# A change to a kernel

A Trainium2 kernel in raw Bass. Each change is traced through the code before it is run; then its result is given, and at the end why.

## The inputs

From the reference program:

~~~python
kernel_name = 'mk_recurrent_d2_jaxref_r8_dbd1b8'
~~~

The reference program's inputs, by name, type and shape:

~~~text
L0_attn_hidden_states: float32 [8, 256, 256]
L0_attn_wq: float32 [256, 256]
L0_attn_bq: float32 [256]
L0_attn_wk: float32 [256, 256]
L0_attn_bk: float32 [256]
L0_attn_wv: float32 [256, 256]
L0_attn_bv: float32 [256]
L0_attn_wo: float32 [256, 256]
L0_attn_bo: float32 [256]
L0_ffn_Wr: float32 [8, 256]
L0_ffn_Wg: float32 [8, 176, 256]
L0_ffn_Wu: float32 [8, 176, 256]
L0_ffn_Wd: float32 [8, 256, 176]
L0_ffn_Wsg: float32 [352, 256]
L0_ffn_Wsu: float32 [352, 256]
L0_ffn_Wsd: float32 [256, 352]
L1_attn_Wq: float32 [2048, 256]
L1_attn_Wk: float32 [2048, 256]
L1_attn_Wv: float32 [2048, 256]
L1_attn_Wg: float32 [2048, 256]
L1_attn_Wo: float32 [256, 2048]
L1_attn_Ws1: float32 [16, 256]
L1_attn_Ws2: float32 [1024, 16]
L1_attn_bs2: float32 [1024]
L1_attn_g_norm_weight: float32 [128]
L1_ffn_rg_w: float32 [16, 256]
L1_ffn_ru_w: float32 [16, 256]
L1_ffn_extra_scale: float32 [16]
L1_ffn_extra_bias: float32 [16]
L1_ffn_Wg: float32 [16, 176, 256]
L1_ffn_Wu: float32 [16, 176, 256]
L1_ffn_Wd: float32 [16, 256, 176]
L1_ffn_Sg: float32 [352, 256]
L1_ffn_Su: float32 [352, 256]
L1_ffn_Sd: float32 [256, 352]
~~~

## The kernel

This version passes the check below. Parts that the changes do not touch are left out, as marked.

~~~python
from contextlib import ExitStack
import numpy as np
import concourse.bass as bass
from concourse import mybir
F32 = mybir.dt.float32
BF16 = mybir.dt.bfloat16
F32R = mybir.dt.float32r
ALU = mybir.AluOpType
ACT = mybir.ActivationFunctionType
AX = mybir.AxisListType
P = 128
BATCH, SEQ, D = 8, 256, 256
TOK = BATCH * SEQ
KC = D // P
TILES = TOK // P
CH = 512
TURNS = TOK // CH
CT = CH // P
ST = SEQ // P
EPS = 1e-5
NEG = -1.0e30
NH0, HD0 = 32, 8
HPQ = 4
PAIRS = NH0 // 2
SLOTS = 2 * PAIRS
# ... lines 26 to 31 stand in the diff
HW = KC * (DK + DK + 2 * DK)
HALF = DK // 2
R1 = 16
SCALE1 = DK ** -0.5
CLAMP = 32.0
PAIR1 = NH1 // 2
RG = 32
RS = 3 * RG
GUW = 2 * F0
EW = KC * GUW + 2 * D
FS_CHUNKS = -(-FS0 // P)
SW = 2 * KC * FS0 + FS_CHUNKS * D
NB0 = TOK * K0 // P + E0 - 1
NB1 = TOK * K1 // P + E1 - 1
BEHIND = 6
LATE = TILES - BEHIND + 1
assert F0 == F1 and FS0 == FS1
RINGX, RINGY, RINGS = 4, 3, 4
RINGT = 4
HCOLS = FS_CHUNKS * P
W0SH = 0
W0Q = W0SH + SW
W0F = W0Q + 4 * KC * D
W1O = NH1 * HW
WCOLS = W1O + NH1 * D
W0V = W1O
W0S = W0F
assert W0V + HPQ * CT * D <= WCOLS and W0F + E0 * EW <= (NH1 - 2) * HW and E1 * EW <= WCOLS
def w1_head(h):
    return (NH1 - 1 - h) * HW
class Count:
    def __init__(self, sem, per, base=0):
        self.sem, self.per, self.base = sem, per, base
    def at(self, turn, n):
        return turn * self.per + (self.base + n)
def build(nc, A, out, phases=3):
    with ExitStack() as ctx:
        def sb(name, shape, dt=F32):
            return ctx.enter_context(nc.sbuf_tensor(name, shape, dt))
        def sem(name):
            return ctx.enter_context(nc.semaphore(name))
        def count(name, per):
            return Count(sem(name), per)
        ps = ctx.enter_context(nc.psum_tensor("ps", [P, 8, 512], F32))
        x_res = sb("x_res", [P, TILES, D])
        weights = sb("weights", [P, WCOLS])
# ... lines 78 to 81 left out
        block_row, first_row = sb("block_row", [P, NB1]), sb("first_row", [P, E1])
        cols = sb("cols", [P, 16])
        bqs = sb("bqs", [P, KC])
        router0 = sb("router0", [P, KC, E0])
        lower0 = sb("lower0", [P, E0 * E0])
# ... lines 87 to 93 left out
        causal = weights[:, W0S + NH1 * M:W0S + NH1 * M + P]
# ... lines 95 to 98 left out
        LEFT = (nc.sbuf_bytes_remaining // 4) - 8
# ... lines 100 to 102 left out
        work = sb("work", [P, LEFT])
        S_AT = LEFT - KC * TOK
        room = {"attention": S_AT, "blocks": S_AT, "stay": S_AT, "slots": S_AT, "experts": S_AT, "route1": LEFT}
        used = {"attention": 0, "blocks": 0, "stay": 0, "slots": SPLIT1, "experts": 0, "route1": S_AT}
# ... lines 107 to 125 left out
        f0_loaded = sem("f0_loaded")
# ... lines 127 to 205 left out
        used["blocks"] = BLOCKS_AT
        NORM0_WORDS = KC * CH + CT * 10
        xb = carve("blocks", RINGX, D)
        yb = carve("blocks", RINGY, D)
        xbT = carve("blocks", 2, 2 * D)
        out_thb = carve("blocks", 2, D)
        h_pad = carve("blocks", 2, HCOLS)
        hbT = carve("blocks", 2, HCOLS)
        th_b = carve("blocks", 2, FS0)
        used["stay"] = max(used["attention"] + NORM0_WORDS, used["blocks"])
# ... lines 216 to 219 left out
        S = work[:, S_AT:LEFT].rearrange("p (c d) -> p c d", c=TILES)
        v0 = weights[:, W0V:W0V + HPQ * CT * D].rearrange("p (j c d) -> p j c d", j=HPQ, c=CT)
        bias_wide = oT0[:, :, 0:P]
        xn_late, xT_late = S[:, 2:2 + TILES - LATE, :], S[:, 8:10, :]
# ... lines 224 to 229 left out
        scores_done = count("scores_done", HEADS2)
# ... lines 231 to 237 left out
        s0_done, s0_ready = count("s0_done", 2), count("s0_ready", 2)
        lg0_done, lg0_copied = count("logits0_done", 1), count("logits0_copied", 1)
        bias_done0, bias_ready0 = sem("out_bias_done"), sem("out_bias_ready")
        xg_zeroed, s_zeroed = sem("xg_zeroed"), sem("s_zeroed")
        class Route:
            def __init__(self, name, experts, top, blocks, words, lower, loop, keep, before=None):
                self.E, self.top, self.NB, self.words, self.lower = experts, top, blocks, words, lower
# ... lines 245 to 260 left out
                used[loop] = max(used[loop], at + blocks * E)
                self.cube = work[:, at:at + blocks * E].rearrange("p (b e) -> p b e", e=E)
# ... lines 263 to 265 left out
                self.blocks, self.start, self.end = carve(loop, E), carve(loop, E), carve(loop, E)
                self.owner = carve(loop, blocks)
                self.coef = carve(keep, top, TILES)
                self.index = carve(keep, top, TILES, dt=mybir.dt.int32)
                self.expert = carve(keep, blocks, dt=mybir.dt.int32)
# ... lines 271 to 350 left out
            def dve_counts(self, dve):
                self.step(dve, dve.tensor_scalar(self.count, self.pos[:, TILES, :], 1.0 / P, (P - 1) / (2.0 * P),
                                                 ALU.mult, ALU.add))
                self.step(dve, dve.tensor_scalar(self.end, self.count, 8388608.0, None, ALU.add))
                self.step(dve, dve.tensor_scalar(self.blocks, self.end, 8388608.0, None, ALU.subtract))
            def dve_starts(self, dve):
                E = self.E
                cube = self.hot[:, 0:E, :]
                low = self.lower[:, :].rearrange("p (e f) -> p e f", e=E)
                self.step(dve, dve.tensor_tensor(cube, low, self.blocks.unsqueeze(1).broadcast_to([P, E, E]), ALU.mult))
                self.step(dve, dve.tensor_reduce(self.start, cube, AX.X, ALU.add))
                self.step(dve, dve.tensor_tensor(self.end, self.start, self.blocks, ALU.add))
            def dve_ranks(self, dve):
                rank = self.pos[:, 0:TILES, :]
                self.step(dve, dve.scalar_tensor_tensor(rank, self.start.unsqueeze(1).broadcast_to([P, TILES, self.E]), float(P),
                                                        rank, ALU.mult, ALU.add))
            def dve_place(self, dve, k):
                rank = self.pos[:, 0:TILES, :]
                self.step(dve, dve.tensor_tensor(self.hot, self.sel[:, k, :, :], rank, ALU.mult))
                self.step(dve, dve.tensor_reduce(self.at[:, k, :], self.hot, AX.X, ALU.add))
            def dve_index(self, dve):
                dve.tensor_copy(self.index, self.at).then_inc(self.slots_ready.sem, 1)
            def dve_slots_of(self, dve, bank):
                self.dve_take_ranks(dve, bank)
                self.dve_counts(dve)
                self.dve_starts(dve)
                self.dve_ranks(dve)
                for k in range(self.top):
                    self.dve_place(dve, k)
                self.dve_index(dve)
            def dve_owners(self, dve):
                E, NB = self.E, self.NB
                cube = self.cube
                dve.wait_ge(self.slots_ready.sem, self.slots_ready.at(0, 1))
                self.step(dve, dve.tensor_tensor(cube, block_row[:, 0:NB].unsqueeze(2).broadcast_to([P, NB, E]),
                                                 self.end.unsqueeze(1).broadcast_to([P, NB, E]), ALU.is_ge))
                self.step(dve, dve.tensor_reduce(self.owner, cube, AX.X, ALU.add))
                dve.tensor_scalar(self.expert, self.owner, float(E - 1), float(self.words), ALU.min, ALU.mult)\
                   .then_inc(self.blocks_ready.sem, 1)
            def pool_scatter(self, pool, rows, c, k, src, done=None):
                pool.indirect_dma_start(out=rows, out_offset=bass.IndirectOffsetOnAxis(ap=self.index[:, k, c:c + 1], axis=0),
                                        in_=src, in_offset=None).then_inc(done or self.scattered.sem, 16)
            def at_all(self):
                return 16 * TILES * self.top
        route0 = Route("layer0", E0, K0, NB0, EW, lower0, "stay", "stay")
        xg0 = nc.dram_tensor("xg0", (NB0 * P, D), F32, kind="Internal").ap()
        yg0 = nc.dram_tensor("yg0", (NB0 * P, D), F32, kind="Internal").ap()
# ... lines 398 to 404 stand in the diff
        xb_loaded = [sem(f"xb_loaded{n}") for n in range(RINGX)]
        y_stored = [sem(f"y_stored{n}") for n in range(RINGY)]
        yk_loaded = [sem(f"yk_loaded{n}") for n in range(2)]
        h_cleared = sem("h_cleared")
        z_step, z_ready, out_th_ready, z_gated, z_mixed, x1_ready = (
            sem(n) for n in ("z_step", "z_ready", "out_th_ready", "z_gated", "z_mixed", "x1_ready"))
        ln_stats, ln_mean, ln_rstd = (carve("stay", *n) for n in ((2, 6), (TILES, 2), (TILES, 2)))
        ln_step, ln_ready, ln_pow, xn1_ready = sem("ln_step"), sem("ln_ready"), sem("ln_pow"), sem("xn1_ready")
        lg1_done, lg1_copied, lg1_gated = sem("lg1_done"), sem("lg1_copied"), sem("lg1_gated")
        def w0(which, kc, a, b):
            at = W0Q + (which * KC + kc) * D
            return weights[:, at + a:at + b]
        def pair_of(s):
            w = s % PAIRS
            return s // PAIRS, w // (PAIRS // 2), (w % (PAIRS // 2)) // 2, (2 * (w % 2), 2 * (w % 2) + 1)
        def head_of(n):
            bb, mt, j, rows = pair_of(n // 2)
            return mt * (NH0 // KC) + rows[n % 2] * HPQ + j
        def pe_queries_keys(pe, t, mt):
            xT = norm0.xT
            if mt == 0:
                pe.wait_ge(norm0.xT_ready.sem, norm0.xT_ready.at(t, KC))
            for which, bank, done in ((0, 2 + mt, q_done), (1, 4 + mt, k_done)):
                for kc in range(KC):
                    last = pe.matmul(ps[:, bank, :], w0(which, kc, mt * P, (mt + 1) * P), xT[:, kc, :],
                                     start=kc == 0, stop=kc == KC - 1)
                last.then_inc(done.sem, 1)
        def pe_attention0(pe, t):
            xT = norm0.xT
            rows7 = ps[:, 7, :]
            def values(half):
                for c in range(2 * half, 2 * half + 2):
                    for kc in range(KC):
                        last = pe.matmul(ps[:, 6 + half, (c % 2) * D:(c % 2 + 1) * D], xT[:, kc, c * P:(c + 1) * P],
                                         w0(2, kc, 0, D), start=kc == 0, stop=kc == KC - 1)
                last.then_inc(v_done.sem, 1)
            def logits(turn):
                for c in range(CT):
                    for kc in range(KC):
                        last = pe.matmul(rows7[:, c * E0:(c + 1) * E0], xT[:, kc, c * P:(c + 1) * P], router0[:, kc, :],
                                         start=kc == 0, stop=kc == KC - 1)
                last.then_inc(lg0_done.sem, 1)
            def bias_row():
                pe.wait_ge(bias_ready0, 1)
                for kc in range(KC):
                    last = pe.matmul(rows7[:, D:2 * D], bias_wide[:, kc, :], w0(3, kc, 0, D), start=kc == 0, stop=kc == KC - 1)
                last.then_inc(bias_done0, 1)
            def beside(s):
# ... lines 453 to 464 left out
                if t == TURNS - 2 and s == 22:
                    pe.wait_ge(o_copied.sem, o_copied.at(t, 1))
                    route0.pe_rank(pe, 6)
                if t < TURNS - 1:
# ... lines 469 to 481 left out
            def scores(s):
                bb, mt, j, rows = pair_of(s)
# ... lines 484 to 491 left out
                heads = [(2 * (s % 2) + hh, qT[32 * r:32 * r + 32, mt, :], kTm[32 * r:32 * r + 32, j, mt, :])
                         for hh, r in enumerate(rows)]
# ... lines 494 to 498 left out
                for bank, q, k in heads:
                    pe.matmul(ps[:, bank, P:BLK], ident_b[:, :], causal_b[:, :], start=False, stop=True,
                              skip_group_check=True).then_inc(scores_done.sem, 1)
# ... lines 502 to 511 left out
            def pv(s):
# ... lines 513 to 515 left out
                if s == PAIRS:
                    if t == 0:
                        pe.wait_ge(bias_ready0, 2)
                    if t < TURNS - 1:
# ... lines 520 to 540 left out
            def project(bb):
                pe.wait_ge(o_ready.sem, o_ready.at(t, bb + 1))
                if t == TURNS - 2 and bb == 0:
# ... lines 544 to 560 left out
            if t < TURNS - 1:
# ... lines 562 to 564 left out
            if t < TURNS - 1:
# ... lines 566 to 568 left out
        def act_attention0(act, t):
# ... lines 570 to 579 left out
            def logits(turn):
                act.wait_ge(lg0_done.sem, lg0_done.at(turn, 1))
                act.copy(route0.logits[:, turn * CT:(turn + 1) * CT, :].rearrange("p c e -> p (c e)"), ps[:, 7, 0:CT * E0])\
# ... lines 583 to 590 left out
            for s in range(SLOTS + LAG):
# ... lines 592 to 609 left out
                if t < TURNS - 1:
# ... lines 611 to 616 left out
                if t == TURNS - 2 and s == 15:
# ... lines 618 to 621 left out
            if t < TURNS - 1:
                queries(t + 1, 0)
                queries(t + 1, 1)
        def dve_attention0(dve, t):
# ... lines 626 to 648 left out
            def keep_out(bb):
                at = t * CT + ST * bb
                dve.wait_ge(s0_done.sem, s0_done.at(t, bb + 1))
                dve.tensor_tensor(S[:, at:at + ST, :], ps[:, 6 + bb, :].rearrange("p (c d) -> p c d", c=ST),
                                  out_bias[:, :].unsqueeze(1).broadcast_to([P, ST, D]), ALU.add).then_inc(s0_ready.sem, 1)
            def x_next(c, n):
                return x_res[:, (t + 1) * CT + c:(t + 1) * CT + c + n, :]
            def beside(s):
                if t == 0 and s == 13:
                    dve.wait_ge(bias_done0, 1)
                    dve.tensor_tensor(out_bias[:, :], ps[:, 7, D:2 * D], out_bias[:, :], ALU.add).then_inc(bias_ready0, 1)
                if t < TURNS - 1:
                    if s == 1:
                        norm0.dve_stats(dve, t + 1, x_next)
                    if s == 3:
                        norm0.dve_scale(dve, t + 1, x_next)
                if t == TURNS - 2:
                    if s == 13:
                        dve.wait_ge(lg0_copied.sem, lg0_copied.at(t + 1, 1))
                        route0.dve_shift(dve, route0.logits, route0.left)
                    if s == 16:
                        route0.dve_softmax(dve)
                    if s == 17:
                        route0.dve_select(dve, 0)
                    if s == 19:
                        route0.dve_select(dve, 1)
                    if s == 20:
                        route0.dve_mask(dve)
                    if s == 24:
                        route0.dve_slots_of(dve, 6)
                    if s == 27:
                        route0.dve_owners(dve)
            if t == 0:
                keys(0, 0)
                keys(0, 1)
            for s in range(SLOTS + LAG):
                if s < SLOTS:
                    b = 2 * (s % 2)
                    sc = ps[:, b:b + 2, :]
                    dve.wait_ge(scores_done.sem, scores_done.at(t, 2 * s + 2))
                    dve.tensor_reduce(nmax[:, s % RING, 0, :], sc[:, :, SEQ:BLK], AX.X, ALU.max, negate=True)\
                       .then_inc(max_ready.sem, 1)
                    dve.tensor_reduce(nmax[:, s % RING, 1, :], sc[:, :, 0:SEQ], AX.X, ALU.max, negate=True)\
                       .then_inc(max_ready.sem, 1)
                if s >= LAG:
                    copy_probs(s - LAG)
                beside(s)
                if s == PAIRS + LAG:
                    inverse(0)
                if s == SLOTS:
                    inverse(1)
            normalise(0)
# ... lines 701 to 707 stand in the diff
            if t < TURNS - 1:
                keys(t + 1, 1)
        def pe_blocks0(pe):
            offset = {}
            def expert_of(b):
                if b == 0:
                    pe.wait_ge(route0.blocks_ready.sem, route0.blocks_ready.at(0, 1))
                offset[b] = pe.value_load(route0.expert[0:1, b:b + 1], min_val=0, max_val=(E0 - 1) * EW)
            def turn_x(n):
                m = n - NB0 - BEHIND
                if n < NB0:
                    pe.wait_ge(xb_loaded[n % RINGX], 16 * (n // RINGX + 1))
                if n >= 2:
                    pe.wait_ge(x_copied, n - 1)
                if m >= 2:
                    pe.wait_ge(lg1_copied, m - 1)
                if n < UNITS:
                    src = xb[:, n % RINGX, :] if n < NB0 else XN[:, n - NB0, :]
                    for kc in range(KC):
                        last = pe.transpose(ps[:, n % 2, kc * P:(kc + 1) * P], src[:, kc * P:(kc + 1) * P], ident[:, :])
                if m >= 0:
                    pe.wait_ge(xn1_ready, m + 1)
                    for kc in range(KC):
                        last = pe.transpose(ps[:, n % 2, D + kc * P:D + (kc + 1) * P], XN[:, m, kc * P:(kc + 1) * P], ident[:, :])
                last.then_inc(x_turned, 1)
            def logits1(n):
                if n < NB0 + BEHIND:
                    return
                pe.wait_ge(x_copied, n + 1)
                for kc in range(KC):
                    last = pe.matmul(ps[:, n % 2, 0:2 * E1], xbT[:, n % 2, D + kc * P:D + (kc + 1) * P], router1[:, kc, :],
                                     start=kc == 0, stop=kc == KC - 1)
                last.then_inc(lg1_done, 1)
            def gate_up(b):
                pe.wait_ge(x_copied, b + 1)
                if b >= 2:
                    pe.wait_ge(h_ready, b - 1)
                for kc in range(KC):
                    last = pe.matmul(ps[:, 2 + b % 2, 0:GUW], xbT[:, b % 2, kc * P:(kc + 1) * P],
                                     experts0[:, bass.ds(offset[b] + kc * GUW, GUW)], start=kc == 0, stop=kc == KC - 1)
                last.then_inc(gu_done, 1)
            def turn_h(n, chunks):
                pe.wait_ge(h_ready, n + 1)
                if n >= 2:
                    pe.wait_ge(hT_copied, n - 1)
                for f in range(chunks):
                    last = pe.transpose(ps[:, 4 + n % 2, f * P:(f + 1) * P], h_pad[:, n % 2, f * P:(f + 1) * P], ident[:, :])
                last.then_inc(h_turned, 1)
            def down(b):
# ... lines 757 to 760 left out
                pe.matmul(ps[:, 6 + b % 2, 0:D], hbT[:, b % 2, 0:P], experts0[:, bass.ds(offset[b] + at, D)],
                          start=True, stop=False)
                pe.matmul(ps[:, 6 + b % 2, 0:D], hbT[:, b % 2, P:2 * P], experts0[:, bass.ds(offset[b] + (at + D), D)],
                          start=False, stop=True).then_inc(y_done, 1)
            def shared_gate_up(n):
                pe.wait_ge(x_copied, n + 1)
                pe.wait_ge(h_ready, n)
                for which in range(2):
                    for kc in range(KC):
                        at = (2 * kc + which) * FS0
                        last = pe.matmul(ps[:, 2 + which, 0:FS0], xbT[:, n % 2, kc * P:(kc + 1) * P], shared0[:, at:at + FS0],
                                         start=kc == 0, stop=kc == KC - 1)
                last.then_inc(gu_done, 1)
            def shared_down(n):
                pe.wait_ge(hT_copied, n + 1)
                pe.wait_ge(y_copied, n - 1)
                for f in range(FS_CHUNKS):
                    at = 2 * KC * FS0 + f * D
                    last = pe.matmul(ps[:, 6 + n % 2, 0:D], hbT[:, n % 2, f * P:(f + 1) * P], shared0[:, at:at + D],
# ... lines 780 to 906 left out
        def dve_blocks0(dve):
            def hidden(n, width):
# ... lines 909 to 912 left out
                if n == 0:
                    dve.wait_ge(h_cleared, 1)
# ... lines 915 to 1006 left out
        def pool_blocks0(pool):
            def mix(c):
                pool.wait_ge(z_gated, c + 1)
                z = zb[:, c % RINGY, :]
                pool.tensor_tensor(z, z, S[:, c, :], ALU.mult).then_inc(z_mixed, 1)
# ... lines 1012 to 1027 left out
            pool.wait_ge(s0_ready.sem, s0_ready.at(TURNS - 1, 2))
# ... lines 1029 to 1070 left out
        route1 = Route("layer1", E1, K1, NB1, EW, lower1, "route1", "keep1", route0)
        xg1 = nc.dram_tensor("xg1", (NB1 * P, D), F32, kind="Internal").ap()
        yg1 = nc.dram_tensor("yg1", (NB1 * P, D), F32, kind="Internal").ap()
# ... lines 1074 to 1096 left out
        def w1(h, at, n):
            at += w1_head(h % NH1)
            return weights[:, at:at + n]
# ... lines 1100 to 1108 left out
        def pe_slots(pe, t, part, beside=False):
# ... lines 1110 to 1167 left out
            def scores1(pp):
# ... lines 1169 to 1172 left out
                for keys, queries, at in ((slice(0, P), slice(0, SEQ), slice(0, SEQ)),
                                          (slice(P, SEQ), slice(P, SEQ), slice(SEQ, BLK))):
                    for half in range(2):
                        for hh in range(2):
                            rows = slice(HALF * hh, HALF * hh + HALF)
                            last = pe.matmul(ps[:, 4 + hh, at], k[rows, half, keys], q[rows, half, queries],
# ... lines 1179 to 1209 left out
            def project(pp):
# ... lines 1211 to 1214 left out
                for hh in range(2):
                    h = 2 * pp + hh
                    for c in range(ST):
                        last = pe.matmul(ps[:, 7, c * D:(c + 1) * D], ogT[:, hh, c * P:(c + 1) * P],
                                         weights[:, W1O + h * D:W1O + (h + 1) * D], start=h == 0 and c == 0,
# ... lines 1220 to 1288 left out
        def act_slots(act, t, part, beside=False):
# ... lines 1290 to 1384 left out
            act.copy(S[:, bass.ds(t * ST, ST), :], ps[:, 7, :].rearrange("p (c d) -> p c d", c=ST)).then_inc(s1_kept.sem, 1)
        def dve_slots(dve, t, x_next, part, beside=None):
# ... lines 1387 to 1406 left out
            def lower_s1(turn, bank=0):
                dve.wait_ge(s1_upper.sem, s1_upper.at(turn, 1))
                rows = slice(2 * RG, RS)
                dve.tensor_tensor(s1_split[rows, :], ps[rows, bank, 0:SEQ], s1_split[rows, :], ALU.subtract).then_inc(s1_ready.sem, 1)
# ... lines 1411 to 1551 left out
                pool.wait_ge(rms_step.sem, rms_step.at(t, 2 * pp + 2))
                pool.tensor_tensor(comb.rearrange(four), rstd1.rearrange(four), rs.rearrange(four), ALU.mult)\
                    .then_inc(comb_ready.sem, 1)
            for pp in (0,) if part == "first" else range(1, PAIR1 + 1):
                further, ahead, now, behind = steps(pp, part)
                if pp == LAST - 2 and part == "middle":
                    norm1.pool_all(pool, t + 1)
                if behind:
                    rms(pp - 1)
                if ahead:
                    lower_es(pp + 1)
                    rotate(2 * pp + 2)
                if now:
                    pool.wait_ge(okp_ready.sem, okp_ready.at(t, pp + 1))
                    pool.tensor_tensor(qe, okp.rearrange("p c h m -> p c (h m)"), enz[:, pp % 2, :, :], ALU.mult)\
                        .then_inc(qe_ready.sem, 1)
                if ahead:
                    rotate_end(2 * pp + 2)
                    rotate(2 * pp + 3)
                    rotate_end(2 * pp + 3)
                if further:
                    lower_vg(pp + 2)
                if beside is not None:
                    beside(pp)
        x4 = carve("experts", RINGX, D)
        xb4T = carve("experts", 2, D)
        y4 = carve("experts", RINGY, D)
        h4 = carve("experts", 2, HCOLS)
        h4T = carve("experts", 2, HCOLS)
        th4 = carve("experts", 2, FS1)
        out_th4 = carve("experts", 2, D)
        yk4 = carve("experts", 2, K1, D)
        z4 = carve("experts", RINGY, D)
        assert used["experts"] <= S_AT - 256 - SW
        shared1 = work[:, S_AT - 256 - SW:S_AT - 256]
        experts1 = weights[:, 0:E1 * EW]
        UNITS1 = NB1 + TILES
        F1_PARTS = PAIR1 + (E1 * EW - W1O + 2 * D - 1) // (2 * D)
        def again(sem, done):
            return Count(sem, 0, done)
        x4_turned, x4_copied = again(x_turned, UNITS + BEHIND), again(x_copied, UNITS + BEHIND)
        gu4_done, th4_ready, half4_step, h4_ready, h4_turned, h4T_copied, y4_done, y4_copied = (
            again(n, UNITS) for n in (gu_done, th_ready, half_step, h_ready, h_turned, hT_copied, y_done, y_copied))
        x4_loaded = [again(xb_loaded[n], 16 * len(range(n, NB0, RINGX))) for n in range(RINGX)]
        y4_stored = [again(y_stored[n], 16 * len(range(n, NB0, RINGY))) for n in range(RINGY)]
# ... lines 1597 to 1603 stand in the diff
                offset[b] = pe.value_load(route1.expert[0:1, b:b + 1], min_val=0, max_val=(E1 - 1) * EW)
            def turn_x(n):
                pe.wait_ge(x4_loaded[n % RINGX].sem, x4_loaded[n % RINGX].at(0, 16 * (n // RINGX + 1)))
                if n >= 2:
                    pe.wait_ge(x4_copied.sem, x4_copied.at(0, n - 1))
                for kc in range(KC):
                    last = pe.transpose(ps[:, n % 2, kc * P:(kc + 1) * P], x4[:, n % RINGX, kc * P:(kc + 1) * P], ident[:, :])
                last.then_inc(x4_turned.sem, 1)
            def gate_up(b):
                pe.wait_ge(x4_copied.sem, x4_copied.at(0, b + 1))
                if b >= 2:
                    pe.wait_ge(h4_ready.sem, h4_ready.at(0, b - 1))
                for kc in range(KC):
                    last = pe.matmul(ps[:, 2 + b % 2, 0:GUW], xb4T[:, b % 2, kc * P:(kc + 1) * P],
                                     experts1[:, bass.ds(offset[b] + kc * GUW, GUW)], start=kc == 0, stop=kc == KC - 1)
                last.then_inc(gu4_done.sem, 1)
            def turn_h(n, chunks):
                pe.wait_ge(h4_ready.sem, h4_ready.at(0, n + 1))
                if n >= 2:
                    pe.wait_ge(h4T_copied.sem, h4T_copied.at(0, n - 1))
                for f in range(chunks):
                    last = pe.transpose(ps[:, 4 + n % 2, f * P:(f + 1) * P], h4[:, n % 2, f * P:(f + 1) * P], ident[:, :])
                last.then_inc(h4_turned.sem, 1)
            def down(b):
                pe.wait_ge(h4T_copied.sem, h4T_copied.at(0, b + 1))
                if b >= 2:
                    pe.wait_ge(y4_copied.sem, y4_copied.at(0, b - 1))
                at = KC * GUW
                pe.matmul(ps[:, 6 + b % 2, 0:D], h4T[:, b % 2, 0:P], experts1[:, bass.ds(offset[b] + at, D)],
                          start=True, stop=False)
                pe.matmul(ps[:, 6 + b % 2, 0:D], h4T[:, b % 2, P:2 * P], experts1[:, bass.ds(offset[b] + (at + D), D)],
                          start=False, stop=True).then_inc(y4_done.sem, 1)
            def shared_gate_up(n):
                pe.wait_ge(x4_copied.sem, x4_copied.at(0, n + 1))
                pe.wait_ge(h4_ready.sem, h4_ready.at(0, n))
                for which in range(2):
                    for kc in range(KC):
                        at = (2 * kc + which) * FS1
                        last = pe.matmul(ps[:, 2 + which, 0:FS1], xb4T[:, n % 2, kc * P:(kc + 1) * P], shared1[:, at:at + FS1],
                                         start=kc == 0, stop=kc == KC - 1)
                last.then_inc(gu4_done.sem, 1)
            def shared_down(n):
                pe.wait_ge(h4T_copied.sem, h4T_copied.at(0, n + 1))
                pe.wait_ge(y4_copied.sem, y4_copied.at(0, n - 1))
                for f in range(FS_CHUNKS):
# ... lines 1649 to 1657 left out
            for b in range(NB1):
                if b + 1 < NB1:
# ... lines 1660 to 1668 left out
            down(NB1 - 2)
            turn_h(NB1 - 1, 2)
            pe.wait_ge(sh1_loaded.sem, sh1_loaded.at(0, 16))
            for c in range(TILES):
                n = NB1 + c
# ... lines 1674 to 1676 left out
                if c == 0:
                    down(NB1 - 1)
# ... lines 1679 to 1682 left out
        def act_blocks1(act):
# ... lines 1684 to 1688 left out
            def tanh(n, width):
# ... lines 1690 to 1692 left out
                act.activation(th4[:, n % 2, 0:width], ps[:, 2 + (n % 2 if n < NB1 else 0), 0:width], ACT.Tanh, scale=0.5)\
# ... lines 1694 to 1709 left out
            for b in range(NB1):
# ... lines 1711 to 1714 left out
            copy_y(NB1 - 2)
            for c in range(TILES):
                n = NB1 + c
# ... lines 1718 to 1720 left out
                if c == 0:
                    copy_y(NB1 - 1)
# ... lines 1723 to 1727 left out
        def dve_blocks1(dve):
            def hidden(n, width):
                routed = n < NB1
# ... lines 1731 to 1733 left out
                if n == 0:
                    dve.wait_ge(h4_cleared.sem, h4_cleared.at(0, 1))
# ... lines 1736 to 1746 left out
            def combine(c):
                n = NB1 + c
# ... lines 1749 to 1754 left out
                for k in range(1, K1):
                    done, at = (z4_step, c * (K1 - 2) + k) if k < K1 - 1 else (z4_ready, c + 1)
# ... lines 1757 to 1760 left out
            def gate_out(c):
# ... lines 1762 to 1765 left out
                dve.tensor_tensor(z, z, S[:, c, :], ALU.mult).then_inc(z4_mixed.sem, 1)
# ... lines 1767 to 1771 left out
            for b in range(NB1):
# ... lines 1773 to 1775 left out
            copy_h(NB1 - 1)
            for c in range(TILES):
                hidden(NB1 + c, FS1)
                if c >= 2:
                    gate_out(c - 2)
                if c >= 1:
                    combine(c - 1)
                if c >= 2:
                    add_out(c - 2)
            combine(TILES - 1)
            for c in (TILES - 2, TILES - 1):
                gate_out(c)
                add_out(c)
        def pool_blocks1(pool):
            def fetch(c):
                if c >= 2:
                    pool.wait_ge(z4_ready.sem, z4_ready.at(0, c - 1))
                for k in range(K1):
                    pool.indirect_dma_start(out=yk4[:, c % 2, k, :], out_offset=None, in_=yg1[:, :],
                                            in_offset=bass.IndirectOffsetOnAxis(ap=route1.index[:, k, c:c + 1], axis=0))\
                        .then_inc(yk4_loaded[c % 2].sem, 16)
            for n in range(RINGY):
                pool.wait_ge(y4_stored[n].sem, y4_stored[n].at(0, 16 * len(range(n, NB1, RINGY))))
            for c in range(TILES):
                fetch(c)
        block = ctx.enter_context(nc.Block())
        first_loads = [(ident, "ident"), (cols, "cols")]
        const_loads = [(causal, "causal"), (router0, "router0"),
                       (lower0, "lower0"), (lower1, "lower1"), (router1, "router1"), (rope, "rope"),
                       (keep_a, "keep_a"), (keep_w, "keep_w"), (s1w, "s1w"),
                       (weights[0:RS, W0S:W0S + NH1 * M], "s2w")]
        row_loads = [(expert_rows[:, 0, :], "extra_scale"),
                     (expert_rows[:, 1, :], "extra_bias"),
                     (out_bias[:, :], "bo"), (block_row[:, :], "block_row"), (first_row[:, :], "first_row")]
        NCONST = 16 * (len(const_loads) + len(row_loads))
        w1_loaded = [sem(f"w1_loaded{n}") for n in range(PAIR1)]
        wo1_loaded = sem("wo1_loaded")
        f1_loaded = sem("f1_loaded")
        stored = sem("stored")
        @block.sync
        def _(sp):
            def load_pair(pp):
                at = w1_head(2 * pp + 1)
                sp.dma_start(weights[:, at:at + 2 * HW], A["w1"][:, at:at + 2 * HW]).then_inc(w1_loaded[pp], 16)
            x_tiles = A["x"].rearrange("b (c p) d -> p (b c) d", p=P)
            sp.dma_start(x_res[:, 0:CT, :], x_tiles[:, 0:CT, :]).then_inc(x_first, 16)
            for dst, name in first_loads:
                sp.dma_start(dst[tuple(slice(None) for _ in dst.shape)], A[name]).then_inc(first_loaded, 16)
            for dst, name in const_loads:
                sp.dma_start(dst[tuple(slice(None) for _ in dst.shape)], A[name]).then_inc(consts_loaded, 16)
# ... lines 1826 to 1842 stand in the diff
                sp.dma_start(xb[:, b % RINGX, :], xg0[b * P:(b + 1) * P, :]).then_inc(xb_loaded[b % RINGX], 16)
            def store_block(b):
                sp.wait_ge(y_copied, b + 1)
                sp.dma_start(yg0[b * P:(b + 1) * P, :], yb[:, b % RINGY, :]).then_inc(y_stored[b % RINGY], 16)
            sp.wait_ge(prob_turned.sem, prob_turned.at(TURNS - 1, HEADS2))
            sp.wait_ge(route0.scattered.sem, route0.scattered.at(0, route0.at_all()))
            for b in range(RINGX):
                load_block(b)
            for b in range(NB0):
                if b == 2:
                    sp.wait_ge(y_copied, 1)
                    sp.dma_start(weights[:, W1O:WCOLS], A["wo1"]).then_inc(wo1_loaded, 16)
                if b + RINGX < NB0:
                    load_block(b + RINGX)
                if b >= 2:
                    store_block(b - 2)
            store_block(NB0 - 2)
            store_block(NB0 - 1)
            for pp in range(1, PAIR1):
                if w1_head(2 * pp + 1) < W0Q:
                    sp.wait_ge(y_done, UNITS)
                load_pair(pp)
            for t in range(BATCH):
                sp.wait_ge(norm1.xn_ready.sem, norm1.xn_ready.at(t, ST))
                sp.dma_start(xn1[t * SEQ:(t + 1) * SEQ, :].rearrange("(c p) d -> p c d", p=P), norm1.xn).then_inc(xn1_stored, 16)
                sp.wait_ge(xn1_stored, 16 * (t + 1))
                for c in range(ST * t, ST * t + ST):
                    if c >= RINGS:
                        sp.wait_ge(xs_scattered[c % RINGS], 16 * K1 * (c // RINGS))
                    sp.dma_start(xs[:, c % RINGS, :], xn1[c * P:(c + 1) * P, :]).then_inc(xs_loaded[c % RINGS], 16)
            for pp in range(PAIR1):
                a, b = w1_head(2 * pp + 1), w1_head(2 * pp + 1) + 2 * HW
                sp.wait_ge(vg_done.sem, vg_done.at(SEQ_END, 2 * pp + 2))
                sp.dma_start(weights[:, a:b], A["f1"][:, a:b]).then_inc(f1_loaded, 16)
            for pp in range(F1_PARTS - PAIR1):
                a, b = W1O + 2 * pp * D, min(W1O + 2 * (pp + 1) * D, E1 * EW)
                sp.wait_ge(out1_done.sem, out1_done.at(SEQ_END, pp + 1))
                sp.dma_start(weights[:, a:b], A["f1"][:, a:b]).then_inc(f1_loaded, 16)
            def load_block(n):
                if n >= RINGX:
                    sp.wait_ge(x4_turned.sem, x4_turned.at(0, n - RINGX + 1))
                src = xg1[n * P:(n + 1) * P, :] if n < NB1 else xn1[(n - NB1) * P:(n - NB1 + 1) * P, :]
                sp.dma_start(x4[:, n % RINGX, :], src).then_inc(x4_loaded[n % RINGX].sem, 16)
            def store_block(b):
                sp.wait_ge(y4_copied.sem, y4_copied.at(0, b + 1))
# ... lines 1888 to 1895 left out
            sp.dma_start(shared1, A["sh1"]).then_inc(sh1_loaded.sem, 16)
            for b in range(NB1):
# ... lines 1898 to 1901 left out
            store_block(NB1 - 2)
            store_block(NB1 - 1)
            x_out = out.rearrange("b (c p) d -> p (b c) d", p=P)
            for c in range(TILES):
                if NB1 + c + RINGX < UNITS1:
                    load_block(NB1 + c + RINGX)
# ... lines 1908 to 1912 left out
        def _(pool):
# ... lines 1914 to 1921 left out
            rows = slice(RG, 2 * RG)
            pool.tensor_tensor(s2_split[rows, :], weights[rows, W0S:W0S + NH1 * M], s2_split[rows, :], ALU.subtract).then_inc(s2_lower, 1)
            pool.wait_ge(s2_lower, 1)
            pool.memset(S, 0.0).then_inc(s_zeroed, 1)
            pool.memset(ones_b[:, :], 1.0).then_inc(pow_rows, 1)
            for t in range(1, TURNS):
                norm0.pool_all(pool, t)
            pool.wait_ge(xg_zeroed, 16 * ZERO_PARTS)
            pool.wait_ge(route0.slots_ready.sem, route0.slots_ready.at(0, 1))
            for c in range(TILES):
                for k in range(K0):
                    pool.wait_ge(scores_done.sem, scores_done.at(TURNS - 1, 2 * (c * K0 + k) + 1))
                    route0.pool_scatter(pool, xg0[:, :], c, k, XN[:, c, :])
            pool.wait_ge(pv_done.sem, pv_done.at(TURNS - 1, HEADS2))
            pool.wait_ge(prob_turned.sem, prob_turned.at(TURNS - 1, HEADS2))
            pool.memset(h_pad, 0.0).then_inc(h_cleared, 1)
# ... lines 1938 to 1953 left out
            pool.memset(h4, 0.0).then_inc(h4_cleared.sem, 1)
            pool_blocks1(pool)
        @block.vector
        def _(dve):
# ... lines 1958 to 1971 left out
            for t in range(TURNS):
# ... lines 1973 to 2016 left out
                    route1.dve_place(dve, 1)
                if pp == RANK_PAIR + 3 and place == "masks":
                    route1.dve_place(dve, 2)
                if pp == RANK_PAIR + 4 and place == "gates":
                    route1.dve_place(dve, 3)
                if pp == RANK_PAIR + 4 and place == "masks":
                    route1.dve_index(dve)
                if pp == RANK_PAIR + 4 and place == "end":
                    route1.dve_owners(dve)
            def next_tokens(t):
                return lambda c, n: x_res[:, (t + 1) * ST + c:(t + 1) * ST + c + n, :]
            dve_slots(dve, 0, next_tokens(0), "middle", choosing)
            dve_slots(dve, 1, next_tokens(1), "middle", placing)
            with dve.Fori(2, SEQ_END) as t:
                dve_slots(dve, t, lambda c, n: x_res[:, bass.ds((t + 1) * ST + c, n), :], "middle")
            dve_slots(dve, SEQ_END, None, "last")
            dve_blocks1(dve)
        @block.scalar
        def _(act):
            act.dma_start(weights[:, W0Q:W0F], A["w0"]).then_inc(w0_loaded, 16)
            norm0.act_all(act, 0)
            act.wait_ge(bias_done, 7)
            act.wait_ge(pow_rows, 6)
            act.wait_ge(consts_loaded, NCONST)
            act.copy(tri_r[:, :], keep_w[:, 0:P])
            act.copy(s2_split[:, :], weights[0:RS, W0S:W0S + NH1 * M]).then_inc(s2_upper, 1)
            for t in range(TURNS):
                act_attention0(act, t)
            act_blocks0(act)
            act_slots(act, 0, "first")
            act_slots(act, 0, "middle", True)
            act_slots(act, 1, "middle")
            with act.Fori(2, SEQ_END) as t:
                act_slots(act, t, "middle")
            act_slots(act, SEQ_END, "last")
            act_blocks1(act)
        @block.tensor
        def _(pe):
            pe.wait_ge(first_loaded, 16 * len(first_loads))
            norm0.pe_all(pe, 0)
            pe.wait_ge(w0_loaded, 16)
            pe_queries_keys(pe, 0, 0)
            pe_queries_keys(pe, 0, 1)
            pe.wait_ge(consts_loaded, NCONST)
            pe.wait_ge(bias_done, 5)
# ... lines 2062 to 2068 stand in the diff
            pe_slots(pe, 1, "middle", True)
            with pe.Fori(2, SEQ_END) as t:
                pe_slots(pe, t, "middle")
            pe_slots(pe, SEQ_END, "last")
            pe_blocks1(pe)
def _constants():
    p = np.arange(P)
    tri_jt = (p[:, None] <= p[None, :]).astype(np.float32)
    one = np.ones((P, P), np.float32)
    bias = np.where(p[None, :] > p[:, None], np.float32(NEG), np.float32(0)).astype(np.float32)
    keep = np.concatenate([tri_jt, one, tri_jt], 1)
    inv_freq = 1.0 / np.float32(10000.0) ** (np.arange(0, DK, 2, dtype=np.float32) / np.float32(DK))
    ang = (np.arange(SEQ, dtype=np.float32)[:, None] * inv_freq[None, :].astype(np.float32)).astype(np.float32)
    cos, sin = np.cos(ang).T.astype(np.float32), np.sin(ang).T.astype(np.float32)
    def lower(e):
        n = np.arange(e)
        return np.ascontiguousarray(np.broadcast_to((n[None, :] < n[:, None]).astype(np.float32).reshape(1, e * e), (P, e * e)))
    return {
        "ident": np.eye(P, dtype=np.float32),
        "causal": bias,
        "lower0": lower(E0), "lower1": lower(E1),
        "rope": np.stack([np.concatenate([a, a], 0) for a in (cos, sin, -sin)], 1),
        "keep_a": keep * np.float32(SCALE1), "keep_w": keep,
    }
def _chunks(w_t):
    return w_t.reshape(KC, P, -1).transpose(1, 0, 2)
def _down(wd, chunks):
    f = wd.shape[-1]
    rows = np.concatenate([np.swapaxes(wd, -1, -2), np.zeros((*wd.shape[:-2], chunks * P - f, D), wd.dtype)], -2)
    return np.moveaxis(rows.reshape(*wd.shape[:-2], chunks, P, D), -2, -3).reshape(*wd.shape[:-2], P, chunks * D)
def _experts(wg, wu, wd):
    gu = np.concatenate([wg, wu], 1)
    e, n, _ = gu.shape
    gu = gu.reshape(e, n, KC, P).transpose(0, 3, 2, 1).reshape(e, P, KC * n)
    return np.concatenate([gu, _down(wd, 2)], 2).transpose(1, 0, 2).reshape(P, -1)
def _shared(sg, su, sd):
    gu = np.stack([sg, su], 0).reshape(2, -1, KC, P).transpose(3, 2, 0, 1).reshape(P, -1)
    return np.concatenate([gu, _down(sd, -(-sd.shape[1] // P))], 1)
def layout(i):
    c = _constants()
    p = np.arange(P)
    mask = ((p[:, None] // HD0) % HPQ == np.arange(HPQ)[None, :]).astype(np.float32)
    col = [i["L0_attn_" + n].reshape(KC, P).T for n in ("bq", "bk", "bv", "bo")]
    c["cols"] = np.concatenate([mask, *col, i["L1_attn_g_norm_weight"].reshape(DK, 1), np.zeros((P, 3), np.float32)], 1)
    c["x"] = i["L0_attn_hidden_states"]
    c["w0"] = np.stack([_chunks(i["L0_attn_" + n].T) for n in ("wq", "wk", "wv", "wo")], 1).reshape(P, -1)
    c["f0"] = _experts(i["L0_ffn_Wg"], i["L0_ffn_Wu"], i["L0_ffn_Wd"])
    c["sh0"] = _shared(i["L0_ffn_Wsg"], i["L0_ffn_Wsu"], i["L0_ffn_Wsd"])
    c["bo"] = i["L0_attn_bo"]
    c["block_row"] = np.arange(NB1, dtype=np.float32)
# ... lines 2119 to 2138 left out
def kernel(**inputs):
# ... lines 2140 to 2143 left out
    A = {k: nc.dram_tensor("in_" + k, v.shape, mybir.dt.from_np(v.dtype), kind="ExternalInput").ap()
         for k, v in arrays.items()}
    out = nc.dram_tensor("out_x", (BATCH, SEQ, D), F32, kind="ExternalOutput").ap()
    build(nc, A, out)
    r = run_bass_kernel_spmd(nc, [{"in_" + k: v for k, v in arrays.items()}], core_ids=[0])
    return r.results[0]["out_x"]
~~~

## The check

Each version is built for the chip and then run in the instruction-level simulator with its race detector on. The run must end, and the outputs must be finite and agree with the reference within bounds. A version can fail by a data race, a semaphore race, a deadlock, NaN or inf, wrong values, a read of memory that it has not written, or a refusal by the build. The simulator fills memory that was never written with NaN and refuses most reads of bytes that still belong to an earlier tile. The race detector takes semaphore waits and drains, with what follows from them, as order. Queue order serves between TensorE's matmuls and transposes, except in the row-tile case below; on another engine it does not order a compute instruction's write after an earlier compute instruction's read, whatever the distance. It also counts as data races, when nothing orders them, two engines on one PSUM bank and 32-partition quadrant, reads included; two matmuls from different row tiles of one tiling mode into one bank and quadrant; and two Pool instructions in which different Q7 cores both read or both write the same 16 partitions, the cores being counted from each operand's start partition. A wait on an engine's compute instruction covers its earlier compute instructions. Most reads of SBUF or PSUM bytes last written under another tensor's name are refused, padding included.

## Change 1, to the kernel above

~~~diff
--- before.py
+++ after.py
@@ -26,6 +26,7 @@
 BLK = 3 * P
 RING = 3
 LAG = 2
+ZB = TILES // 4
 E0, F0, K0, FS0 = 8, 176, 2, 352
 E1, F1, K1, FS1 = 16, 176, 4, 352
 NH1, DK, M = 16, 128, 64
@@ -398,7 +399,7 @@
         experts0 = weights[:, W0F:W0F + E0 * EW]
         shared0 = weights[:, W0SH:W0SH + SW]
         UNITS = NB0 + TILES
-        ZERO_PARTS = -(-NB0 // TILES) - (-NB1 // TILES)
+        ZERO_PARTS = -(-NB0 // ZB) - (-NB1 // ZB)
         x_turned, x_copied, gu_done, th_ready = sem("x_turned"), sem("x_copied"), sem("gu_done"), sem("th_ready")
         half_step, h_ready, h_turned, hT_copied = sem("half_step"), sem("h_ready"), sem("h_turned"), sem("hT_copied")
         y_done, y_copied = sem("y_done"), sem("y_copied")
@@ -701,7 +702,7 @@
             normalise(1)
             if t < TURNS - 1:
                 keys(t + 1, 0)
-            if t == 0:
+            if t == TURNS - 1:
                 dve.wait_ge(xg_zeroed, 16 * ZERO_PARTS)
             keep_out(0)
             keep_out(1)
@@ -1597,7 +1598,7 @@
         yk4_loaded = [again(yk_loaded[n], 16 * K0 * TILES // 2) for n in range(2)]
         z4_ready, out_th4_ready, z4_gated, z4_mixed, x2_ready = (
             again(n, TILES) for n in (z_ready, out_th_ready, z_gated, z_mixed, x1_ready))
-        h4_cleared, z4_step, sh1_loaded = again(h_cleared, 1), again(z_step, 0), again(f0_loaded, 32)
+        h4_cleared, z4_step, sh1_loaded = again(h_cleared, 1), again(z_step, 0), again(f0_loaded, 16 * (E0 + 1))
         def pe_blocks1(pe):
             offset = {}
             def expert_of(b):
@@ -1826,17 +1827,26 @@
             for dst, name in row_loads:
                 sp.dma_start(dst, A[name].partition_broadcast(P)).then_inc(consts_loaded, 16)
             sp.dma_start(x_res[:, CT:TILES, :], x_tiles[:, CT:TILES, :]).then_inc(x_loaded, 16)
-            load_pair(0)
-            sp.dma_start(shared0, A["sh0"]).then_inc(f0_loaded, 16)
             sp.wait_ge(s2_lower, 1)
             sp.wait_ge(bias_done, 6)
-            sp.dma_start(experts0, A["f0"]).then_inc(f0_loaded, 16)
             sp.wait_ge(s_zeroed, 1)
+            slot = 8
             for rows, blocks in ((xg0, NB0), (xg1, NB1)):
-                for b0 in range(0, blocks, TILES):
-                    b1 = min(b0 + TILES, blocks)
-                    sp.dma_start(rows[b0 * P:b1 * P, :].rearrange("(b p) d -> p b d", p=P), S[:, 0:b1 - b0, :])\
+                for b0 in range(0, blocks, ZB):
+                    b1 = min(b0 + ZB, blocks)
+                    sp.wait_ge(scores_done.sem, scores_done.at(0, 2 * slot))
+                    sp.dma_start(rows[b0 * P:b1 * P, :].rearrange("(b p) d -> p b d", p=P), S[:, TILES - ZB:TILES - ZB + b1 - b0, :])\
                       .then_inc(xg_zeroed, 16)
+                    slot += 2
+            for e in range(E0):
+                sp.wait_ge(scores_done.sem, scores_done.at(0, 2 * slot))
+                sp.dma_start(weights[:, W0F + e * EW:W0F + (e + 1) * EW], A["f0"][:, e * EW:(e + 1) * EW]).then_inc(f0_loaded, 16)
+                slot += 4
+            sp.wait_ge(scores_done.sem, scores_done.at(0, 2 * slot))
+            sp.dma_start(shared0, A["sh0"]).then_inc(f0_loaded, 16)
+            slot += 4
+            sp.wait_ge(scores_done.sem, scores_done.at(0, 2 * slot))
+            load_pair(0)
             def load_block(b):
                 if b >= RINGX:
                     sp.wait_ge(x_turned, b - RINGX + 1)
@@ -2062,7 +2072,7 @@
             pe.wait_ge(pow_rows, 7)
             for t in range(TURNS):
                 pe_attention0(pe, t)
-            pe.wait_ge(f0_loaded, 32)
+            pe.wait_ge(f0_loaded, 16 * (E0 + 1))
             pe_blocks0(pe)
             pe_slots(pe, 0, "first")
             pe_slots(pe, 0, "middle")
~~~

### Trace

1. The hunks, in the diff's order.
 - A new constant `ZB = TILES // 4`. TOK = 2048, so TILES = 16 and ZB = 4.
 - `ZERO_PARTS` is divided by ZB instead of TILES. It sets the thresholds on `xg_zeroed`.
 - In `dve_attention0`, the wait on `xg_zeroed` before `keep_out` moves from t == 0 to t == TURNS - 1. This touches S.
 - `sh1_loaded` gets base 16 * (E0 + 1) on `f0_loaded`.
 - On the SP queue, the zeroing source becomes S[:, 12:16], in parts of 4 blocks. `experts0` is loaded in 8 pieces. Every piece, `shared0` and `load_pair(0)` are paced by `scores_done`.
 - PE waits for `f0_loaded` at 16 * (E0 + 1) before `pe_blocks0`.

2. Zeroing count. NB0 = 2048*2/128 + 7 = 39 and NB1 = 2048*4/128 + 15 = 79. `-(-NB0 // ZB) - (-NB1 // ZB)` gives 10 + 20 = 30, a threshold of 480. The loop `range(0, blocks, ZB)` makes 10 trips for xg0 (b0 = 0, 4, ..., 36) and 20 for xg1 (0, ..., 76), with 16 on each: 480. The two agree.

3. Shapes of the parts. A first trip has b0 = 0, b1 = 4: DRAM [128, 4, 256] from `S[:, 12:16, :]`. The last trip on xg0 has b0 = 36, b1 = 39: `TILES - ZB + b1 - b0` is 15, so S[:, 12:15], three tiles for three blocks. The last trip on xg1 is 76 to 79, again three. Nothing leaves S or either DRAM tensor, and every row of both is covered.

4. Can SP's new waits be met? `scores` increments `scores_done` once per head, two per slot, over SLOTS = 32 slots, and DVE's `at(t, 2 * s + 2)` reaches 64 in a turn. Four turns give 256.
 The first zero part waits for 16 (turn 0). The sixteenth has slot 38, a wait for 76 (turn 1). The thirtieth has slot 66, a wait for 132 (turn 2, after two slots).
 After that slot is 68. The experts wait at slots 68, 72, ..., 96, hence 136 to 192. `shared0` waits at slot 100, value 200, and `load_pair(0)` at slot 104, value 208. All stay under 256, and the sequence is monotone.

5. Is there a cycle through these waits? DVE at t = 3 holds `keep_out` until 480. The last part is issued once scores reach 132, in turn 2. By DVE's own trip through turn 3 it has already waited for `scores_done.at(3, 64)` = 256, so nothing SP needs lies behind that DVE wait. Pool waits for 480 only after `norm0.pool_all` for turns 1 to 3, so the normalisation that the turns need is not held by it. The inputs attention needs (`x_tiles`, `first_loads`, `const_loads`, `row_loads`) are issued on SP before the first new wait; `w0` is issued from ACT. The removed early loads, sh0 and pair 0, feed the blocks and layer 1. No cycle appears.

6. Do the zeroing DMAs race with DVE's writes into S? `keep_out` writes tiles t*4 + 2*bb, two at a time: tiles 0–3 at t = 0, 4–7 at t = 1, 8–11 at t = 2, and 12–15 at t = 3. The source is 12–15. So turns 0 to 2 are disjoint from it even while parts are in flight, and turn 3 writes after `dve.wait_ge(xg_zeroed, 16 * ZERO_PARTS)`, the full count. The Trainium skill's DMA page says only the full increment means all data landed; 480 is the full sum of 30 DMAs, so sharing one semaphore among them is harmless here.

7. Does the moved wait drop another order? At t = 0 it also put `keep_out` behind Pool's `pool.memset(S, 0.0)`, through SP's `s_zeroed` wait. Tiles 0–3 are still overwritten at t = 0 by DVE, so an order against that memset is needed. Pool issues `memset(ones_b...).then_inc(pow_rows, 1)` after memset(S), and PE does `pe.wait_ge(pow_rows, 7)` before `pe_attention0`.
 Could seven be reached without the ones_b memset? ACT's `act.wait_ge(pow_rows, 6)` precedes its `s2_split` copy, whose result Pool's subtraction needs, and Pool waits for `s2_lower` before memset(S). So six increments come before ones_b, and its own increment is the seventh if the unseen lines add no more. PE's waiting for 7 fits exactly that. The check lets a wait on a compute instruction cover its engine's earlier compute instructions, so PE follows memset(S); `dve.wait_ge(s0_done.sem, s0_done.at(t, bb + 1))` then carries that to DVE. The order holds without the SP path.

8. `out_bias` in `keep_out`: did the t == 0 wait help there? DVE adds into it at s == 13 with `bias_ready0`; PE waits for `bias_ready0` 2 in `pv` at PAIRS of turn 0, before projecting. `s0_done` brings this back to DVE. Zeroing was not involved.

9. Scatter order. Pool's `pool.wait_ge(xg_zeroed, 16 * ZERO_PARTS)` stands before the first `pool_scatter` on xg0. Layer 1's scatter follows later on Pool, so xg1 is covered too.

10. Expert pieces. W0SH = 0, SW = 2*2*352 + 3*256 = 2176, W0Q = 2176, W0F = 4224, and EW = 2*352 + 512 = 1216. Piece 0 covers 4224 to 5440; piece 7 ends at 13952. `_experts` lays the host array as P by e by EW, so `A["f0"][:, e * EW:(e + 1) * EW]` is expert e, placed where `experts0` expects it.
 Piece 0 covers s2w (4224–5248) and `causal` (5248–5376). SP still waits for `s2_lower` 1 and `bias_done` 6 beforehand, the guards the single load had, and the write now comes later still. The W0 weights (2176–4224), which PE reads through turn 3, are not touched; v0 begins at W1O = 16384.

11. `shared0` fills 0–2176 and pair 0 fills `w1_head(1)` = 14336 to 16384. Neither meets the experts, w0 or v0, so landing during turn 3 changes no reader. PE's layer 1 use of pair 0 goes by `w1_loaded[0]`, whose count is unchanged.

12. `f0_loaded`. Eight experts plus `shared0` add 9 * 16 = 144. PE waits for 16 * (E0 + 1) = 144, the total, before any `value_load` or matmul of the blocks, so no partial count is used. `sh1_loaded` has base 144, and its `at(0, 16)` is 160. The sh1 DMA is issued after the blocks that PE begins past 144, so it cannot fill in for an f0 piece.

13. SP's later lines. `prob_turned.at(TURNS - 1, HEADS2)` and the scattered wait follow `load_pair(0)`. Scatter on Pool needs only 480, already issued by then, and `scores_done`. The other pair loads overlapping the experts come after `store_block(NB0 - 1)`, untouched.

14. Weighing. Counts, addresses and thresholds agree. The riskiest new access is DVE's write of S tiles 0–3 at t = 0, without the old wait; `pe.wait_ge(pow_rows, 7)` followed by `s0_done` closes it against the memset, and the choice of tiles 12–15 closes it against the DMA reads. The remaining doubt is the unseen `pow_rows` increments. The forecast is a pass.

Verdict before the run: it passes the check (chance of passing: 91 in 100).

### Result

The version passed the check. It also gave the right result on a Trainium2 chip.

## Why change 1 passed

A near version failed with a data race:

~~~text
RaceCondition: Single-core race (core 0)
WRITE(work) without proper synchronization with prior op READ(work) that updates xg_zeroed to 464, but this WRITE only waited on xg_zeroed >= 0. The prior op is SDMA packets on HWDGE queue of SP (qSPDynamicHW) engines 0,1,2,3,4,5,6,7,8,9,10,11,12,13,14,15 (#47 on engine 0).
Prior Instruction I-131 :  SP DMACopy wait:S[scores_done]>=128 out=[dt.float32@xg1_set+2359296:[[256, 128], [32768, 4], [1, 256]]] in=[dt.float32@work_set+23015:[[24039, 128], [256, 4], [1, 256]]] queue=qSPDynamicHW mode=Copy oob_is_err=True cce_op=AluOpType.bypass single_packet=False ant_dge_precooked=True  update:S[xg_zeroed]+=16
[cut]
~~~

From that version to this one:

~~~diff
--- before.py
+++ after.py
@@ -703,7 +703,7 @@
             if t < TURNS - 1:
                 keys(t + 1, 0)
-            keep_out(0)
             if t == TURNS - 1:
                 dve.wait_ge(xg_zeroed, 16 * ZERO_PARTS)
+            keep_out(0)
             keep_out(1)
             if t < TURNS - 1:
~~~

The place that could most easily have broken is `keep_out(0)` at the last turn. The zeroing parts read `S[:, TILES - ZB:TILES - ZB + b1 - b0, :]`, tiles 12 to 15 at most. With CT = 4 and ST = 2, `keep_out(0)` writes tiles 12 and 13 at t = 3, while turns 0 to 2 stay within tiles 0 to 11. `dve.wait_ge(xg_zeroed, 16 * ZERO_PARTS)`, 480 for 30 parts, stands before both calls and orders the write after every read.

The near version has `keep_out(0)` ahead of that wait. Its message fits: `xg_zeroed to 464` is the 29th part (29 * 16), its wait of 128 is 2 * (8 + 2 * 28), and its output offset 2359296 is row block 72. The input offset 23015 with row 24039 gives S_AT = 19943, so 23015 is the start of tile 12. The WRITE is not named; it is likely `keep_out(0)` at t = 3.

The rule comes from the message and the check: a compute write needs a wait after an SP DMA's earlier read of the same bytes. The `scores_done` waits order only the issue of the DMA. The DMA skill page agrees that only the full completion increment tells that it is done.

The trace in hindsight. Step 6 decided it: tiles 0 to 11 are disjoint from the source, and the turn 3 write follows the full 480.

Step 13 is false in "Scatter on Pool needs only 480": Pool also waits on `route0.slots_ready.at(0, 1)`. That increment comes from `dve_index`, reached at t = TURNS - 2, s == 24, before DVE's moved wait, so no cycle follows.

Step 7 rested on left-out `pow_rows` increments and the unseen `s2_upper` wait; the result settles that doubt for the simulator. Steps 9 and 11 lean on left-out layer 1 lines. Step 14 ranks the turn 0 write as riskiest, while the near version's run shows the last turn breaking once the wait is late.

To carry over. When a DMA source is narrowed to part of a buffer so that a wait can move later, list which iteration's writes reach that part and check that the full-count wait precedes the first of them.
